# Second layer delayed by one oct in the software pipeline, with a bf16 three-part bias matmul and re-tagged working buffers

A Trainium2 kernel in Tile, reviewed for correctness before it was run.

## The reference

~~~python
import numpy as np
import jax
import jax.numpy as jnp
def _softmax(x, axis=-1):
    return jax.nn.softmax(x, axis=axis)
def _gelu(x):
    return jax.nn.gelu(x, approximate=True)
def _silu(x):
    return jax.nn.silu(x)
def _sigmoid(x):
    return jax.nn.sigmoid(x)
def _layernorm(x, axis=-1, eps=1e-05):
    m = jnp.mean(x, axis=axis, keepdims=True)
    v = jnp.var(x, axis=axis, keepdims=True)
    return (x - m) / jnp.sqrt(v + eps)
def _scatter_add(tgt, idx, src, axis=0):
    return tgt.at[idx].add(src)
def _segment_sum(src, seg, n):
    return jax.ops.segment_sum(src, seg, n)
kernel_name = 'mk_gnn_resnorm_d1_gnn_r8_304728'
def setup_inputs(seed: int=0):
    np.random.seed(seed)
    _w = jnp.asarray
    def _rec_inputs():
        import jax
        import jax.numpy as jnp
        _gk = jax.random.key(seed)
        x = -0.000202 + 1 * jax.random.normal(jax.random.fold_in(_gk, 1), (12500, 64), jnp.float32)
        src = jax.random.randint(jax.random.fold_in(_gk, 2), (400000,), 0, 12500, jnp.int32)
        dst = jax.random.randint(jax.random.fold_in(_gk, 3), (400000,), 0, 12500, jnp.int32)
        _o = jnp.argsort(dst, stable=True)
        src = src[_o]
        dst = dst[_o]
        edge_attr_16 = 0.000196303 + 1.00016 * jax.random.normal(jax.random.fold_in(_gk, 11), (400000, 16), jnp.float32)
        return (x, src, dst, edge_attr_16)
    x, src, dst, edge_attr_16 = _rec_inputs()
    def _L0_gnn_setup():
        import jax, jax.numpy as jnp
        import numpy as np
        N_NODES = 12500
        N_EDGES = 200000
        HIDDEN = 64
        EDGE_DIM = 16
        key = jax.random.key(seed)
        ks = jax.random.split(key, 9)
        x = jax.random.normal(ks[0], (N_NODES, HIDDEN), dtype=jnp.float32)
        edge_index = jax.random.randint(ks[1], (2, N_EDGES), 0, N_NODES, dtype=jnp.int32)
        edge_attr = jax.random.normal(ks[2], (N_EDGES, EDGE_DIM), dtype=jnp.float32)
        s1 = 1.0 / np.sqrt(HIDDEN * 2 + EDGE_DIM)
        s2 = 1.0 / np.sqrt(HIDDEN)
        s3 = 1.0 / np.sqrt(HIDDEN * 2)
        W1 = jax.random.uniform(ks[3], (HIDDEN * 2 + EDGE_DIM, HIDDEN), jnp.float32, -s1, s1)
        b1 = jax.random.uniform(ks[4], (HIDDEN,), jnp.float32, -s1, s1)
        W2 = jax.random.uniform(ks[5], (HIDDEN, HIDDEN), jnp.float32, -s2, s2)
        b2 = jax.random.uniform(ks[6], (HIDDEN,), jnp.float32, -s2, s2)
        W3 = jax.random.uniform(ks[7], (HIDDEN * 2, HIDDEN), jnp.float32, -s3, s3)
        b3 = jax.random.uniform(ks[8], (HIDDEN,), jnp.float32, -s3, s3)
        return {'x': x, 'edge_index': edge_index, 'edge_attr': edge_attr, 'W1': W1, 'b1': b1, 'W2': W2, 'b2': b2, 'W3': W3, 'b3': b3}
    _L0_gnn_all = _L0_gnn_setup()
    _L0_gnn_in = {k: v for k, v in _L0_gnn_all.items() if k in ('W1', 'b1', 'W2', 'b2', 'W3', 'b3')}
    del _L0_gnn_all
    return {'x': x, 'src': src, 'dst': dst, 'edge_attr_16': edge_attr_16, 'L0_gnn_W1': _L0_gnn_in['W1'], 'L0_gnn_b1': _L0_gnn_in['b1'], 'L0_gnn_W2': _L0_gnn_in['W2'], 'L0_gnn_b2': _L0_gnn_in['b2'], 'L0_gnn_W3': _L0_gnn_in['W3'], 'L0_gnn_b3': _L0_gnn_in['b3']}
def reference(x, src, dst, edge_attr_16, L0_gnn_W1, L0_gnn_b1, L0_gnn_W2, L0_gnn_b2, L0_gnn_W3, L0_gnn_b3):
    import jax
    import jax.numpy as jnp
    def _L0_gnn_ref(x, edge_index, edge_attr, W1, b1, W2, b2, W3, b3):
        import jax, jax.numpy as jnp
        import numpy as np
        N_NODES = 12500
        N_EDGES = 200000
        HIDDEN = 64
        EDGE_DIM = 16
        src, dst = (edge_index[0], edge_index[1])
        m_in = jnp.concatenate([x[src], x[dst], edge_attr], axis=-1)
        h = jax.nn.silu(m_in @ W1 + b1)
        messages = jax.nn.silu(h @ W2 + b2)
        agg = jax.ops.segment_sum(messages, dst, num_segments=x.shape[0])
        node_in = jnp.concatenate([x, agg], axis=-1)
        return jax.nn.silu(node_in @ W3 + b3)
    edge_index = jnp.stack([src, dst])
    x = _layernorm(x + _L0_gnn_ref(x, edge_index, edge_attr_16, L0_gnn_W1, L0_gnn_b1, L0_gnn_W2, L0_gnn_b2, L0_gnn_W3, L0_gnn_b3), axis=-1)
    return x
_drawn_inputs = setup_inputs
def setup_inputs(seed=0):
    import zlib
    import numpy as np
    out = dict(_drawn_inputs(seed))
    spreads = {}
    factors = {}
    for name, (base, spread) in spreads.items():
        noise = np.random.default_rng([zlib.crc32(name.encode()), seed]).standard_normal(out[name].shape)
        drawn = base * np.exp(spread * noise) if base else spread * noise
        out[name] = jnp.asarray(drawn.astype(out[name].dtype))
    for name, factor in factors.items():
        out[name] = (out[name] * factor).astype(out[name].dtype)
    return out
~~~

## The kernel before

This version passed the check below.

~~~python
from contextlib import ExitStack
import concourse.bass as bass
import concourse.tile as tile
from concourse import mybir
from concourse.bass import ds
from concourse.masks import make_identity
from concourse._compat import with_exitstack
F32 = mybir.dt.float32
I32 = mybir.dt.int32
AF = mybir.ActivationFunctionType
OP = mybir.AluOpType
AX = mybir.AxisListType
PSUM = bass.MemoryType.PSUM
DRAM = bass.MemoryType.DRAM
ENG = mybir.EngineType
P = 128
G = 4
CT = 24
OT = 8
W = 112
AHEAD = 3
RAW = 12
TABLES = 4
LAG = CT * P // 32
U = 125
NACC = 4
GAHEAD = 2
@with_exitstack
def kernel_body(
    ctx: ExitStack,
    tc: tile.TileContext,
    x: bass.AP,
    xt: bass.AP,
    src_c: bass.AP,
    dst_c: bass.AP,
    dst_row: bass.AP,
    attr_t: bass.AP,
    base: bass.AP,
    w1: bass.AP,
    b1: bass.AP,
    w2: bass.AP,
    b2: bass.AP,
    w3: bass.AP,
    b3: bass.AP,
    out: bass.AP,
    edges: int,
):
    nc = tc.nc
    N, D = x.shape
    const = ctx.enter_context(tc.tile_pool(name="const", bufs=1))
    dram = ctx.enter_context(tc.tile_pool(name="dram", bufs=1, space=DRAM))
    pa = dram.tile([N, D], F32, name="pa")
    badi = const.tile([1, 1], I32, name="badi")
    ident = const.tile([P, P], F32, name="ident")
    make_identity(nc, ident)
    with ExitStack() as inner:
        windows(inner, tc, ident, badi, pa, x, xt, src_c, dst_c, dst_row, attr_t, base, w1, b1, w2, b2, w3, b3, out, edges)
    flag = nc.values_load(badi[0:1, 0:1], min_val=0, max_val=2 * P,
                          skip_runtime_bounds_check_because="a count of partitions")
    with tc.If(flag > 0):
        general(tc, ident, x, xt, src_c, dst_c, dst_row, attr_t, w1, b1, w2, b2, w3, b3, out, edges)
def windows(ctx, tc, ident, badi, pa, x, xt, src_c, dst_c, dst_row, attr_t, base, w1, b1, w2, b2, w3, b3, out, edges):
    nc = tc.nc
    N, D = x.shape
    NP = xt.shape[1]
    A = attr_t.shape[0]
    TILES = edges // P
    NCH = base.shape[1]
    assert W + A == P and N + W <= NP
    const = ctx.enter_context(tc.tile_pool(name="fconst", bufs=1))
    fast = ctx.enter_context(tc.tile_pool(name="fast", bufs=1))
    sc = fast.tile([P, TILES], I32, name="sc")
    nc.sync.dma_start(sc[:, :CT], src_c[:, :CT])
    bi = fast.tile([1, NCH], I32, name="bi")
    nc.sync.dma_start(bi, base)
    dc = fast.tile([P, TILES], I32, name="dc")
    nc.sync.dma_start(dc[:, :CT], dst_c[:, :CT])
    w1ab = const.tile([D, 2, D], F32, name="w1ab")
    nc.sync.dma_start(w1ab, w1[0:2 * D, :].rearrange("(s k) m -> k s m", k=D))
    w1d = const.tile([P, P], F32, name="w1d")
    nc.vector.memset(w1d, 0.0)
    b1s = const.tile([P, 1], F32, name="b1s")
    w2d = const.tile([P, P], F32, name="w2d")
    nc.vector.memset(w2d, 0.0)
    w3s = const.tile([P, D], F32, name="w3s")
    for s in range(2):
        h = slice(s * D, (s + 1) * D)
        nc.scalar.dma_start(w1d[h, h], w1[0:D, :])
        nc.scalar.dma_start(b1s[h, :], b1.rearrange("(k o) -> k o", o=1))
        nc.scalar.dma_start(w2d[h, h], w2)
        nc.scalar.dma_start(w3s[h, :], w3[D:2 * D, :])
    w3x = const.tile([D + 1, D], F32, name="w3x")
    nc.scalar.dma_start(w3x[0:D, :], w3[0:D, :])
    nc.scalar.dma_start(w3x[D:D + 1, :], b3.rearrange("(o k) -> o k", o=1))
    b2r = const.tile([1, OT, D], F32, name="b2r")
    nc.scalar.dma_start(b2r, b2.rearrange("(o i k) -> o i k", o=1, i=1).to_broadcast([1, OT, D]))
    ones = const.tile([1, P], F32, name="ones")
    nc.vector.memset(ones, 1.0)
    onec = const.tile([P, 1], F32, name="onec")
    nc.vector.memset(onec, 1.0)
    zero = const.tile([P, 1], F32, name="zero")
    nc.vector.memset(zero, 0.0)
    pre = ctx.enter_context(tc.tile_pool(name="pre", bufs=2))
    mis = ctx.enter_context(tc.tile_pool(name="mis", bufs=2, space=PSUM))
    XC = 2048
    xqs = {}
    def table(c):
        n = min(4 * P, N - c)
        if c % XC == 0:
            xqs[0] = pre.tile([D, XC], F32, name="xq")
            w = min(XC, NP - c)
            nc.sync.dma_start(xqs[0][:, :w], xt[:, c:c + w])
        ps = mis.tile([P, 4, D], F32, name="mm")
        k = (n + P - 1) // P
        for i in range(k):
            o = c % XC + i * P
            nc.tensor.matmul(ps[:, i, :], xqs[0][:, o:o + P], w1ab[:, 0, :], start=True, stop=True)
        t = pre.tile([P, 4, D], F32, name="t")
        nc.vector.tensor_copy(t[:, :k], ps[:, :k])
        f = n // P
        if f:
            nc.scalar.dma_start(pa[c:c + f * P, :].rearrange("(i p) d -> p i d", p=P), t[:, :f])
        if n % P:
            nc.scalar.dma_start(pa[c + f * P:c + n, :], t[:n % P, f, :])
    agg = fast.tile([P, NP], F32, name="agg")
    bf = fast.tile([1, NCH], F32, name="bf")
    nc.vector.tensor_copy(bf, bi)
    rowi = fast.tile([P, W], I32, name="rowi")
    nc.gpsimd.iota(rowi, pattern=[[1, W]], base=0, channel_multiplier=0)
    row = fast.tile([P, W], F32, name="row")
    nc.vector.tensor_copy(row, rowi)
    coli = fast.tile([P, 1], I32, name="coli")
    nc.gpsimd.iota(coli, pattern=[[0, 1]], base=0, channel_multiplier=1)
    colf = fast.tile([P, 1], F32, name="colf")
    nc.vector.tensor_copy(colf, coli)
    wb = fast.tile([P, NCH], F32, name="wb")
    wps = ctx.enter_context(tc.tile_pool(name="wps", bufs=1, space=PSUM))
    wrow = wps.tile([P, 512], F32, name="wrow")
    wn = wrow[:, 3 * W:3 * W + NCH]
    assert 3 * W + NCH <= 512
    pb = mis.tile([P, NCH], F32, name="mm")
    nc.tensor.matmul(pb, ones, bf, start=True, stop=True)
    nc.vector.tensor_copy(wb, pb)
    nc.vector.tensor_scalar(wn, pb, colf, None, op0=OP.add)
    xw = []
    for k in range(3):
        t = fast.tile([P, D], F32, name=f"xw{k}")
        nc.sync.dma_start(t[W:P, :], w1[2 * D:2 * D + A, :])
        xw.append(t)
    octs = []
    for c in range(NCH):
        t1 = min(TILES, (c + 1) * CT)
        octs += [(c, t, min(OT, t1 - t), t == c * CT, t + OT >= t1) for t in range(c * CT, t1, OT)]
    with tc.tile_pool(name="gat", bufs=AHEAD + 2) as gat, tc.tile_pool(name="hot", bufs=3) as hot, \
            tc.tile_pool(name="work", bufs=2) as work, tc.tile_pool(name="win", bufs=2) as win, \
            tc.tile_pool(name="ps1", bufs=2, space=PSUM) as ps1, \
            tc.tile_pool(name="ps2", bufs=2, space=PSUM) as ps2, \
            tc.tile_pool(name="psa", bufs=1, space=PSUM) as psa, \
            tc.tile_pool(name="nx", bufs=2) as nx, tc.tile_pool(name="nv", bufs=1) as nv:
        got, loaded, made = {}, {}, {}
        winrow, winreg = {}, {}
        sums = psa.tile([P, 2, W], F32, name="pg")
        def gather(o):
            c, t0, n, first, last = octs[o]
            ga = gat.tile([P, OT, D], F32, name="ga")
            if n % 2:
                nc.vector.memset(ga[:, n, :], 0.0)
            for i in range(n):
                nc.gpsimd.indirect_dma_start(
                    out=ga[:, i, :], out_offset=None, in_=x if o < RAW else pa[:, :],
                    in_offset=bass.IndirectOffsetOnAxis(ap=sc[:, t0 + i:t0 + i + 1], axis=0))
            got[o] = ga
        def window(c):
            regs = nc.values_load(bi[0:1, c:c + 1], engines=(ENG.SP, ENG.DVE), min_val=0, max_val=N - 1,
                                  skip_runtime_bounds_check_because="dst names a node")
            winreg[c] = regs
            xr = win.tile([D, W], F32, name="xr")
            nc.sync.dma_start(xr, xt[:, ds(regs, W)])
            pw = mis.tile([P, D], F32, name="mm")
            nc.tensor.matmul(pw[0:W, :], xr, w1ab[:, 1, :], start=True, stop=True)
            nc.vector.tensor_copy(xw[c % 3][0:W, :], pw[0:W, :])
            r = wrow[:, c % 3 * W:(c % 3 + 1) * W]
            nc.vector.tensor_scalar(r, row, wb[:, c:c + 1], None, op0=OP.add)
            winrow[c] = r
        def load(o):
            c, t0, n, first, last = octs[o]
            n2 = n + n % 2
            e = slice(t0 * P, (t0 + n2) * P)
            dr = hot.tile([W, OT * P], I32, name="dr")
            nc.sync.dma_start(dr[:, :n2 * P], dst_row[:, e].to_broadcast([W, n2 * P]))
            oh = hot.tile([P, OT * P], F32, name="oh")
            nc.sync.dma_start(oh[W:P, :n2 * P], attr_t[:, e])
            loaded[o] = dr, oh
        def first_layer(o):
            c, t0, n, first, last = octs[o]
            n2 = n + n % 2
            k = n2 // 2
            ga = got.pop(o)
            dr, oh = loaded.pop(o)
            nc.vector.tensor_tensor(oh[0:W, :n2 * P], dr[:, :n2 * P], wn[0:W, c:c + 1].to_broadcast([W, n2 * P]),
                                    op=OP.is_equal)
            eh = hot.tile([P, OT, W], F32, name="eh")
            nc.vector.tensor_tensor(eh[:, :n], winrow[c][:, None, :].to_broadcast([P, n, W]),
                                    dc[:, t0:t0 + n, None].to_broadcast([P, n, W]), op=OP.is_equal)
            p1 = ps1.tile([P, OT // 2, P], F32, name="p1")
            ohv = oh.rearrange("p (i s e) -> p s i e", s=2, e=P)
            for s in range(2):
                nc.tensor.matmul(p1[s * D:(s + 1) * D, :k], xw[c % 3], ohv[:, s, :k], start=True, stop=False,
                                 skip_group_check=True)
            if o < RAW:
                pt = mis.tile([P, OT // 2, P], F32, name="mm")
                for i in range(k):
                    nc.tensor.matmul(pt[:, i, :], ga[:, 2 * i:2 * i + 2, :].rearrange("p s d -> p (s d)"), ident,
                                     start=True, stop=True)
                xg = work.tile([P, OT // 2, P], F32, name="xg")
                nc.vector.tensor_copy(xg[:, :k], pt[:, :k])
                nc.tensor.matmul(p1[:, :k], w1d, xg[:, :k], start=False, stop=True, skip_group_check=True)
            for i in range(k if o >= RAW else 0):
                nc.tensor.matmul(p1[:, i, :], ga[:, 2 * i:2 * i + 2, :].rearrange("p s d -> p (s d)"), ident,
                                 start=False, stop=(i == k - 1), skip_group_check=True)
            h = work.tile([P, OT // 2, P], F32, name="h")
            nc.scalar.activation(h[:, :k], p1[:, :k], AF.Silu, bias=b1s)
            made[o] = h, eh
        def second_layer(o):
            c, t0, n, first, last = octs[o]
            n2 = n + n % 2
            k = n2 // 2
            h, eh = made.pop(o)
            p2 = ps2.tile([P, OT, D], F32, name="p2")
            nc.tensor.matmul(p2[:, :n2, :], ones, b2r[:, :n2, :], start=True, stop=False, skip_group_check=True)
            for i in range(k):
                nc.tensor.matmul(p2[:, 2 * i:2 * i + 2, :].rearrange("p s d -> p (s d)"), h[:, i, :], w2d,
                                 start=False, stop=(i == k - 1), skip_group_check=True)
            m = work.tile([P, OT, D], F32, name="m")
            nc.scalar.activation(m[:, :n2], p2[:, :n2], AF.Silu)
            made[o] = m, eh
        def add_up(o):
            c, t0, n, first, last = octs[o]
            m, eh = made.pop(o)
            pg = sums[:, c % 2, :]
            for i in range(n):
                s = i % 2
                nc.tensor.matmul(pg[s * D:(s + 1) * D, :], m[:, i, :], eh[:, i, :],
                                 start=(first and i < 2), stop=(last and i >= n - 2), skip_group_check=True)
            if last:
                a = agg[:, ds(winreg[c], W)]
                nc.vector.tensor_tensor(a, a, pg, op=OP.add)
        groups = [(c, min(G * P, N - c)) for c in range(0, N, G * P)]
        NG = len(groups)
        v = nv.tile([P, NG, G, D], F32, name="v")
        mv = nv.tile([P, NG * G, 2], F32, name="mv")
        rstd = nv.tile([P, NG * G], F32, name="rstd")
        eps = nv.tile([P, 1], F32, name="eps")
        xo = [nv.tile([D + 1, G * P], F32, name=f"xo{k}") for k in range(2)]
        def node(q):
            c, n = groups[q]
            p = n // G
            assert p * G == n
            xa = nx.tile([P, G, D], F32, name="xa")
            nc.sync.dma_start(xa[:p], x[c:c + n, :].rearrange("(p i) d -> p i d", i=G))
            xc = xo[q % 2]
            nc.sync.dma_start(xc[0:D, :n], xt[:, c:c + n])
            po = mis.tile([P, G, D], F32, name="mm")
            av = agg[:, c:c + n].rearrange("k (p i) -> k i p", i=G)
            xv = xc[:, :n].rearrange("k (p i) -> k i p", i=G)
            for i in range(G):
                nc.tensor.matmul(po[:p, i, :], xv[:, i], w3x, start=True, stop=False)
                nc.tensor.matmul(po[:p, i, :], av[:, i], w3s, start=False, stop=True)
            z = nx.tile([P, G, D], F32, name="z")
            nc.scalar.activation(z[:p], po[:p], AF.Silu)
            nc.vector.tensor_add(v[:p, q], xa[:p], z[:p])
            st = nx.tile([P, G, 6], F32, name="st")
            for i in range(G):
                nc.vector.bn_stats(st[:p, i, :], v[:p, q, i, :])
                nc.vector.bn_aggr(mv[:p, q * G + i, :], st[:p, i, :])
        def roots(q0, q1):
            r = rstd[:, q0 * G:q1 * G]
            nc.scalar.activation(r, mv[:, q0 * G:q1 * G, 1], AF.Sqrt, bias=eps)
            nc.vector.reciprocal(r, r)
        def store(q):
            c, n = groups[q]
            p = n // G
            for i in range(G):
                j = q * G + i
                nc.vector.tensor_scalar(v[:p, q, i, :], v[:p, q, i, :], mv[:p, j, 0:1], rstd[:p, j:j + 1],
                                        op0=OP.subtract, op1=OP.mult)
            nc.sync.dma_start(out[c:c + n, :].rearrange("(p i) d -> p i d", i=G), v[:p, q])
        STEP = CT * P * N // edges
        due = [-(-(c + n + LAG) // STEP) for c, n in groups]
        RB = 6
        todo = {}
        for q in range(NG):
            if due[q] < NCH:
                todo.setdefault(due[q], []).append(lambda q=q: node(q))
                if q % RB == RB - 1:
                    todo[due[q]].append(lambda q=q: roots(q - RB + 1, q + 1))
                    for r in range(RB):
                        at = min(due[q] + 1 + r // 2, NCH - 1)
                        todo.setdefault(at, []).append(lambda g=q - RB + 1 + r: store(g))
        early = sum(d < NCH for d in due)
        rest = early - early % RB
        NO = len(octs)
        for o in range(min(AHEAD, NO)):
            gather(o)
        window(0)
        load(0)
        load(1)
        tables = list(range(0, N, 4 * P))
        per = -(-len(tables) // TABLES)
        for o in range(NO):
            for c in tables[o * per:(o + 1) * per]:
                table(c)
            if o == 0:
                nc.sync.dma_start(sc[:, CT:], src_c[:, CT:])
                nc.sync.dma_start(dc[:, CT:], dst_c[:, CT:])
            if o == 0:
                for k in range(0, NP, 2048):
                    n = min(2048, NP - k)
                    nc.scalar.activation(agg[:, k:k + n], zero.to_broadcast([P, n]), AF.Copy)
            if o == RAW:
                nc.vector.memset(mv, 1.0)
                nc.vector.memset(eps, 1e-5)
                for t in xo:
                    nc.vector.memset(t[D:D + 1, :], 1.0)
            if o + AHEAD < NO:
                gather(o + AHEAD)
            if o + 2 < NO:
                load(o + 2)
            if o + 2 < NO and octs[o + 2][3]:
                window(octs[o + 2][0])
            first_layer(o)
            if o:
                add_up(o - 1)
            if octs[o][3]:
                for f in todo.get(octs[o][0], []):
                    f()
            second_layer(o)
        off = nv.tile([P, TILES], F32, name="off")
        full = (TILES // CT) * CT
        nc.vector.tensor_tensor(off[:, :full].rearrange("p (c t) -> p c t", t=CT),
                                dc[:, :full].rearrange("p (c t) -> p c t", t=CT),
                                wb[:, :full // CT, None].to_broadcast([P, full // CT, CT]), op=OP.subtract)
        if full < TILES:
            nc.vector.tensor_scalar(off[:, full:], dc[:, full:], wb[:, NCH - 1:NCH], None, op0=OP.subtract)
        evi = nv.tile([P, NCH], I32, name="evi")
        nc.gpsimd.iota(evi, pattern=[[STEP, NCH]], base=0, channel_multiplier=0)
        lag = nv.tile([P, NCH], F32, name="lag")
        nc.vector.tensor_tensor(lag, evi, wb, op=OP.subtract)
        lim = nv.tile([P, 3], F32, name="lim")
        nc.vector.tensor_reduce(lim[:, 0:1], off, AX.X, OP.min)
        nc.vector.tensor_reduce(lim[:, 1:2], off, AX.X, OP.max)
        nc.vector.tensor_reduce(lim[:, 2:3], lag, AX.X, OP.max)
        bad = nv.tile([P, 3], F32, name="bad")
        nc.vector.tensor_scalar(bad[:, 0:1], lim[:, 0:1], 0.0, None, op0=OP.is_lt)
        nc.vector.tensor_scalar(bad[:, 1:2], lim[:, 1:2], float(W - 1), None, op0=OP.is_gt)
        nc.vector.tensor_scalar(bad[:, 2:3], lim[:, 2:3], float(LAG), None, op0=OP.is_gt)
        pc = mis.tile([1, 3], F32, name="mm")
        nc.tensor.matmul(pc, onec, bad, start=True, stop=True)
        bs = nv.tile([1, 1], F32, name="bs")
        nc.vector.tensor_reduce(bs, pc, AX.X, OP.add)
        nc.vector.tensor_copy(badi, bs)
        add_up(NO - 1)
        for q in range(early, NG):
            node(q)
        roots(rest, NG)
        for q in range(rest, NG):
            store(q)
@with_exitstack
def general(ctx, tc, ident, x, xt, src_c, dst_c, dst_row, attr_t, w1, b1, w2, b2, w3, b3, out, edges):
    nc = tc.nc
    N, D = x.shape
    A = attr_t.shape[0]
    turns = edges // (U * P)
    assert turns * U * P == edges
    ROWS = N + P
    dram = ctx.enter_context(tc.tile_pool(name="gdram", bufs=1, space=DRAM))
    const = ctx.enter_context(tc.tile_pool(name="gconst", bufs=1))
    pa = dram.tile([N, D], F32, name="gpa")
    pb = dram.tile([N, D], F32, name="gpb")
    accs = [dram.tile([ROWS, D], F32, name=f"acc{k}") for k in range(NACC)]
    w1ab = const.tile([D, 2, D], F32, name="gw1ab")
    nc.sync.dma_start(w1ab, w1[0:2 * D, :].rearrange("(s k) m -> k s m", k=D))
    w1c = const.tile([A, D], F32, name="w1c")
    nc.sync.dma_start(w1c, w1[2 * D:2 * D + A, :])
    b1c = const.tile([D, 1], F32, name="b1c")
    nc.sync.dma_start(b1c, b1.rearrange("(k o) -> k o", o=1))
    w2b = const.tile([D + 1, D], F32, name="w2b")
    nc.sync.dma_start(w2b[0:D, :], w2)
    nc.sync.dma_start(w2b[D:D + 1, :], b2.rearrange("(o k) -> o k", o=1))
    w3x = const.tile([D, D], F32, name="gw3x")
    nc.sync.dma_start(w3x, w3[0:D, :])
    w3b = const.tile([D + 1, D], F32, name="w3b")
    nc.sync.dma_start(w3b[0:D, :], w3[D:2 * D, :])
    nc.sync.dma_start(w3b[D:D + 1, :], b3.rearrange("(o k) -> o k", o=1))
    before = const.tile([P, P], F32, name="before")
    col = const.tile([P, P], I32, name="col")
    nc.gpsimd.iota(col, pattern=[[1, P]], base=0, channel_multiplier=-1)
    nc.vector.tensor_scalar(before, col, 0.0, None, op0=OP.is_lt)
    spare = const.tile([P, 1], F32, name="spare")
    sparei = const.tile([P, 1], I32, name="sparei")
    nc.gpsimd.iota(sparei, pattern=[[0, 1]], base=N, channel_multiplier=1)
    nc.vector.tensor_copy(spare, sparei)
    ht = []
    for k in range(3):
        h = const.tile([D + 1, G * P], F32, name=f"ht{k}")
        nc.vector.memset(h[D:D + 1, :], 1.0)
        ht.append(h)
    node_groups = [(c, min(G * P, N - c)) for c in range(0, N, G * P)]
    def tiles(c, n):
        return [(i, min(P, n - i * P)) for i in range((n + P - 1) // P)]
    with tc.tile_pool(name="gpre", bufs=3) as pre, tc.tile_pool(name="zero", bufs=1) as zp, \
            tc.tile_pool(name="gpre_ps", bufs=4, space=PSUM) as pps:
        width = ROWS * D // P
        assert width * P == ROWS * D
        zero = zp.tile([P, width], F32, name="zero")
        nc.gpsimd.memset(zero, 0.0)
        for a in accs:
            nc.scalar.dma_start(bass.AP(tensor=a.tensor, offset=a.offset, ap=[[width, P], [1, width]]), zero)
        for c, n in node_groups:
            xc = pre.tile([D, G * P], F32, name="gxc")
            nc.sync.dma_start(xc[:, :n], xt[:, c:c + n])
            ps = pps.tile([P, G, 2 * D], F32, name="gps")
            t = pre.tile([P, G, 2 * D], F32, name="gt")
            for i, p in tiles(c, n):
                nc.tensor.matmul(ps[:p, i, :], xc[:, i * P:i * P + p], w1ab.rearrange("k s m -> k (s m)"),
                                 start=True, stop=True)
                nc.vector.tensor_copy(t[:p, i], ps[:p, i])
                r = slice(c + i * P, c + i * P + p)
                nc.sync.dma_start(pa[r, :], t[:p, i, :D])
                nc.sync.dma_start(pb[r, :], t[:p, i, D:])
    groups = [(t, min(G, U - t)) for t in range(0, U, G)]
    with tc.tile_pool(name="turn", bufs=1) as turn, tc.tile_pool(name="ggat", bufs=GAHEAD + 2) as gat, \
            tc.tile_pool(name="gwork", bufs=2) as work, tc.tile_pool(name="sums", bufs=3) as sums, \
            tc.tile_pool(name="gps1", bufs=2, space=PSUM) as ps1, \
            tc.tile_pool(name="gps2", bufs=2, space=PSUM) as ps2, \
            tc.tile_pool(name="gps3", bufs=2, space=PSUM) as ps3:
        with tc.For_i(0, turns, 1) as it:
            si = turn.tile([P, U], I32, name="si")
            nc.sync.dma_start(si, src_c[:, ds(it * U, U)])
            di = turn.tile([P, U], I32, name="di")
            nc.sync.dma_start(di, dst_c[:, ds(it * U, U)])
            df = turn.tile([P, U], F32, name="df")
            nc.vector.tensor_copy(df, di)
            off = turn.tile([P, U], F32, name="goff")
            nc.vector.tensor_scalar(off, df, spare, -1.0, op0=OP.subtract, op1=OP.mult)
            got, done = {}, {}
            def gather(g):
                t0, n = groups[g]
                ga = gat.tile([P, G, D], F32, name="gga")
                gb = gat.tile([P, G, D], F32, name="gb")
                for i in range(n):
                    for o, table, ix in ((ga, pa, si), (gb, pb, di)):
                        nc.gpsimd.indirect_dma_start(
                            out=o[:, i, :], out_offset=None, in_=table[:, :],
                            in_offset=bass.IndirectOffsetOnAxis(ap=ix[:, t0 + i:t0 + i + 1], axis=0))
                at = gat.tile([A, G * P], F32, name="at")
                e = it * (U * P) + t0 * P
                nc.sync.dma_start(at[:, :n * P], attr_t[:, ds(e, n * P)])
                dr = gat.tile([P, G * P], I32, name="gdr")
                nc.sync.dma_start(dr[:, :n * P], dst_row[:, ds(e, n * P)].to_broadcast([P, n * P]))
                got[g] = ga, gb, at, dr
            def compute(g):
                t0, n = groups[g]
                ga, gb, at, dr = got.pop(g)
                w = n * P
                same = work.tile([P, G, P], F32, name="same")
                nc.vector.tensor_tensor(same[:, :n], dr.rearrange("p (g e) -> p g e", g=G)[:, :n],
                                        df[:, t0:t0 + n, None].to_broadcast([P, n, P]), op=OP.is_equal)
                earlier = work.tile([P, G, P], F32, name="earlier")
                nc.vector.tensor_tensor(earlier[:, :n], same[:, :n],
                                        before[:, None, :].to_broadcast([P, n, P]), op=OP.mult)
                cnt = work.tile([P, G], F32, name="cnt")
                nc.vector.tensor_reduce(cnt[:, :n], earlier[:, :n], AX.X, OP.add)
                move = work.tile([P, G], F32, name="move")
                nc.vector.scalar_tensor_tensor(move[:, :n], cnt[:, :n], 0.0, off[:, t0:t0 + n],
                                               op0=OP.is_gt, op1=OP.mult)
                ix = sums.tile([P, G], I32, name="ix")
                nc.vector.tensor_tensor(ix[:, :n], move[:, :n], df[:, t0:t0 + n], op=OP.add)
                p1 = ps1.tile([D, G * P], F32, name="gp1")
                nc.tensor.matmul(p1[:, :w], w1c, at[:, :w], start=True, stop=False, skip_group_check=True)
                for i in range(n):
                    c = slice(i * P, (i + 1) * P)
                    nc.tensor.matmul(p1[:, c], ga[:, i, :], ident, start=False, stop=False, skip_group_check=True)
                    nc.tensor.matmul(p1[:, c], gb[:, i, :], ident, start=False, stop=(i == n - 1),
                                     skip_group_check=True)
                h = ht[g % len(ht)]
                nc.scalar.activation(h[0:D, :w], p1[:, :w], AF.Silu, bias=b1c)
                p2 = ps2.tile([P, G, D], F32, name="gp2")
                for i in range(n):
                    nc.tensor.matmul(p2[:, i, :], h[:, i * P:(i + 1) * P], w2b, start=True, stop=True)
                m = work.tile([P, G, D], F32, name="gm")
                nc.scalar.activation(m[:, :n], p2[:, :n], AF.Silu)
                p3 = ps3.tile([P, G, D], F32, name="p3")
                for i in range(n):
                    nc.tensor.matmul(p3[:, i, :], same[:, i, :], m[:, i, :], start=True, stop=True)
                s = sums.tile([P, G, D], F32, name="s")
                nc.scalar.copy(s[:, :n], p3[:, :n])
                done[g] = s, ix
            def scatter(g):
                t0, n = groups[g]
                s, ix = done.pop(g)
                for i in range(n):
                    nc.gpsimd.indirect_dma_start(
                        out=accs[(t0 + i) % NACC][:, :],
                        out_offset=bass.IndirectOffsetOnAxis(ap=ix[:, i:i + 1], axis=0),
                        in_=s[:, i, :], in_offset=None, compute_op=OP.add)
            for g in range(min(GAHEAD, len(groups))):
                gather(g)
            for g in range(len(groups)):
                if g + GAHEAD < len(groups):
                    gather(g + GAHEAD)
                compute(g)
                if g:
                    scatter(g - 1)
            scatter(len(groups) - 1)
    with tc.tile_pool(name="ld", bufs=3) as ld, tc.tile_pool(name="nw", bufs=3) as nw, \
            tc.tile_pool(name="np1", bufs=3, space=PSUM) as np1, \
            tc.tile_pool(name="np2", bufs=3, space=PSUM) as np2:
        NG = len(node_groups)
        v = const.tile([P, NG, G, D], F32, name="gv")
        mv = const.tile([P, NG * G, 2], F32, name="gmv")
        nc.vector.memset(mv, 1.0)
        for k, (c, n) in enumerate(node_groups):
            xc = ld.tile([D, G * P], F32, name="gxn")
            nc.sync.dma_start(xc[:, :n], xt[:, c:c + n])
            pt = np1.tile([D, G * P], F32, name="pt")
            po = np2.tile([P, G, D], F32, name="gpo")
            h = ht[k % len(ht)]
            for i, p in tiles(c, n):
                r = slice(c + i * P, c + i * P + p)
                parts = []
                for q in range(NACC):
                    a = ld.tile([P, D], F32, name=f"a{q}")
                    nc.sync.dma_start(a[:p], accs[q][r, :])
                    parts.append(a)
                for q in range(1, NACC):
                    nc.vector.tensor_add(parts[0][:p], parts[0][:p], parts[q][:p])
                e = slice(i * P, i * P + p)
                nc.tensor.transpose(pt[:, e], parts[0][:p, :], ident[:p, :p])
                nc.scalar.copy(h[0:D, e], pt[:, e])
                nc.tensor.matmul(po[:p, i, :], xc[:, e], w3x, start=True, stop=False)
                nc.tensor.matmul(po[:p, i, :], h[:, e], w3b, start=False, stop=True)
                z = nw.tile([P, D], F32, name="gz")
                nc.scalar.activation(z[:p], po[:p, i], AF.Silu)
                nc.scalar.dma_start(v[:p, k, i, :], x[r, :])
                nc.vector.tensor_add(v[:p, k, i, :], v[:p, k, i, :], z[:p])
                st = nw.tile([P, 6], F32, name="gst")
                nc.vector.bn_stats(st[:p], v[:p, k, i, :])
                nc.vector.bn_aggr(mv[:p, k * G + i, :], st[:p])
        rstd = const.tile([P, NG * G], F32, name="grstd")
        eps = const.tile([P, 1], F32, name="geps")
        nc.vector.memset(eps, 1e-5)
        nc.scalar.activation(rstd, mv[:, :, 1], AF.Sqrt, bias=eps)
        nc.vector.reciprocal(rstd, rstd)
        for k, (c, n) in enumerate(node_groups):
            for i, p in tiles(c, n):
                j = k * G + i
                nc.vector.tensor_scalar(v[:p, k, i, :], v[:p, k, i, :], mv[:p, j, 0:1], rstd[:p, j:j + 1],
                                        op0=OP.subtract, op1=OP.mult)
                nc.sync.dma_start(out[c + i * P:c + i * P + p, :], v[:p, k, i, :])
def kernel(x, src, dst, edge_attr_16, L0_gnn_W1, L0_gnn_b1, L0_gnn_W2, L0_gnn_b2, L0_gnn_W3, L0_gnn_b3):
    import numpy as np
    import concourse.bacc as bacc
    from concourse.bass_utils import run_bass_kernel_spmd
    x = np.ascontiguousarray(x)
    n, d = x.shape
    e, a = edge_attr_16.shape
    tiles = e // P
    assert tiles * P == e
    pad = (tiles % 2) * P
    dst = np.asarray(dst)
    arrays = {
        "x": x,
        "xt": np.concatenate([x, np.zeros((P, d), x.dtype)]).T,
        "src_c": np.asarray(src).reshape(tiles, P).T,
        "dst_c": dst.reshape(tiles, P).T,
        "dst_row": np.concatenate([dst, np.full(pad, -1, dst.dtype)])[None],
        "attr_t": np.concatenate([np.asarray(edge_attr_16), np.zeros((pad, a), x.dtype)]).T,
        "base": dst[::CT * P][None],
        "w1": L0_gnn_W1, "b1": L0_gnn_b1, "w2": L0_gnn_W2, "b2": L0_gnn_b2, "w3": L0_gnn_W3, "b3": L0_gnn_b3,
    }
    arrays = {f"in_{k}": np.ascontiguousarray(v) for k, v in arrays.items()}
    nc = bacc.Bacc("TRN2", target_bir_lowering=False, num_devices=1)
    args = [nc.dram_tensor(k, v.shape, mybir.dt.from_np(v.dtype), kind="ExternalInput").ap() for k, v in arrays.items()]
    args.append(nc.dram_tensor("out_0", (n, d), F32, kind="ExternalOutput").ap())
    with tile.TileContext(nc) as tc:
        kernel_body(tc, *args, e)
    r = run_bass_kernel_spmd(nc, [arrays], core_ids=[0])
    return r.results[0]["out_0"]
~~~

## The change

The change deepens the software pipeline of the windowed edge path. In each trip the tensor engine runs the first layer of oct `o`, the aggregation of oct `o - 2` and the second layer of oct `o - 1`, so the second layer no longer waits on an activation issued in the same trip. The fp32 bias matmul of the second layer becomes one bf16 matmul with K=3, with `b2` split into three bf16 parts that sum back to its fp32 value. `eh` gets its own four-slot pool, `xg` shares the slots of `m` to pay for it, and the raw-gather phase is extended from 12 to 14 octs.

~~~diff
--- before.py
+++ after.py
@@ -5,8 +5,9 @@
 from concourse.bass import ds
 from concourse.masks import make_identity
 from concourse._compat import with_exitstack
 F32 = mybir.dt.float32
+BF16 = mybir.dt.bfloat16
 I32 = mybir.dt.int32
 AF = mybir.ActivationFunctionType
 OP = mybir.AluOpType
 AX = mybir.AxisListType
@@ -18,9 +19,9 @@
 CT = 24
 OT = 8
 W = 112
 AHEAD = 3
-RAW = 12
+RAW = 14
 TABLES = 4
 LAG = CT * P // 32
 U = 125
 NACC = 4
@@ -91,10 +92,21 @@
         nc.scalar.dma_start(w3s[h, :], w3[D:2 * D, :])
     w3x = const.tile([D + 1, D], F32, name="w3x")
     nc.scalar.dma_start(w3x[0:D, :], w3[0:D, :])
     nc.scalar.dma_start(w3x[D:D + 1, :], b3.rearrange("(o k) -> o k", o=1))
-    b2r = const.tile([1, OT, D], F32, name="b2r")
-    nc.scalar.dma_start(b2r, b2.rearrange("(o i k) -> o i k", o=1, i=1).to_broadcast([1, OT, D]))
+    left = const.tile([1, D], F32, name="left")
+    nc.scalar.dma_start(left, b2.rearrange("(o k) -> o k", o=1))
+    b2p = const.tile([3, D], BF16, name="b2p")
+    for s in range(3):
+        part = const.tile([1, D], BF16, name=f"part{s}")
+        nc.vector.tensor_copy(part, left)
+        if s < 2:
+            nc.vector.tensor_tensor(left, left, part, op=OP.subtract)
+        nc.scalar.dma_start(b2p[s:s + 1, :], part)
+    b2r = const.tile([3, OT, D], BF16, name="b2r")
+    nc.vector.tensor_copy(b2r, b2p[:, None, :].to_broadcast([3, OT, D]))
+    one3 = const.tile([3, P], BF16, name="one3")
+    nc.vector.memset(one3, 1.0)
     ones = const.tile([1, P], F32, name="ones")
     nc.vector.memset(ones, 1.0)
     onec = const.tile([P, 1], F32, name="onec")
     nc.vector.memset(onec, 1.0)
@@ -151,8 +163,9 @@
     for c in range(NCH):
         t1 = min(TILES, (c + 1) * CT)
         octs += [(c, t, min(OT, t1 - t), t == c * CT, t + OT >= t1) for t in range(c * CT, t1, OT)]
     with tc.tile_pool(name="gat", bufs=AHEAD + 2) as gat, tc.tile_pool(name="hot", bufs=3) as hot, \
+            tc.tile_pool(name="ehp", bufs=4) as ehp, \
             tc.tile_pool(name="work", bufs=2) as work, tc.tile_pool(name="win", bufs=2) as win, \
             tc.tile_pool(name="ps1", bufs=2, space=PSUM) as ps1, \
             tc.tile_pool(name="ps2", bufs=2, space=PSUM) as ps2, \
             tc.tile_pool(name="psa", bufs=1, space=PSUM) as psa, \
@@ -198,9 +211,9 @@
             ga = got.pop(o)
             dr, oh = loaded.pop(o)
             nc.vector.tensor_tensor(oh[0:W, :n2 * P], dr[:, :n2 * P], wn[0:W, c:c + 1].to_broadcast([W, n2 * P]),
                                     op=OP.is_equal)
-            eh = hot.tile([P, OT, W], F32, name="eh")
+            eh = ehp.tile([P, OT, W], F32, name="eh")
             nc.vector.tensor_tensor(eh[:, :n], winrow[c][:, None, :].to_broadcast([P, n, W]),
                                     dc[:, t0:t0 + n, None].to_broadcast([P, n, W]), op=OP.is_equal)
             p1 = ps1.tile([P, OT // 2, P], F32, name="p1")
             ohv = oh.rearrange("p (i s e) -> p s i e", s=2, e=P)
@@ -211,9 +224,9 @@
                 pt = mis.tile([P, OT // 2, P], F32, name="mm")
                 for i in range(k):
                     nc.tensor.matmul(pt[:, i, :], ga[:, 2 * i:2 * i + 2, :].rearrange("p s d -> p (s d)"), ident,
                                      start=True, stop=True)
-                xg = work.tile([P, OT // 2, P], F32, name="xg")
+                xg = work.tile([P, OT // 2, P], F32, name="m")
                 nc.vector.tensor_copy(xg[:, :k], pt[:, :k])
                 nc.tensor.matmul(p1[:, :k], w1d, xg[:, :k], start=False, stop=True, skip_group_check=True)
             for i in range(k if o >= RAW else 0):
                 nc.tensor.matmul(p1[:, i, :], ga[:, 2 * i:2 * i + 2, :].rearrange("p s d -> p (s d)"), ident,
@@ -226,9 +239,9 @@
             n2 = n + n % 2
             k = n2 // 2
             h, eh = made.pop(o)
             p2 = ps2.tile([P, OT, D], F32, name="p2")
-            nc.tensor.matmul(p2[:, :n2, :], ones, b2r[:, :n2, :], start=True, stop=False, skip_group_check=True)
+            nc.tensor.matmul(p2[:, :n2, :], one3, b2r[:, :n2, :], start=True, stop=False, skip_group_check=True)
             for i in range(k):
                 nc.tensor.matmul(p2[:, 2 * i:2 * i + 2, :].rearrange("p s d -> p (s d)"), h[:, i, :], w2d,
                                  start=False, stop=(i == k - 1), skip_group_check=True)
             m = work.tile([P, OT, D], F32, name="m")
@@ -325,17 +338,18 @@
             if o + AHEAD < NO:
                 gather(o + AHEAD)
             if o + 2 < NO:
                 load(o + 2)
+            first_layer(o)
             if o + 2 < NO and octs[o + 2][3]:
                 window(octs[o + 2][0])
-            first_layer(o)
-            if o:
-                add_up(o - 1)
-            if octs[o][3]:
-                for f in todo.get(octs[o][0], []):
+            if o >= 2:
+                add_up(o - 2)
+            if o >= 1 and octs[o - 1][3]:
+                for f in todo.get(octs[o - 1][0], []):
                     f()
-            second_layer(o)
+            if o >= 1:
+                second_layer(o - 1)
         off = nv.tile([P, TILES], F32, name="off")
         full = (TILES // CT) * CT
         nc.vector.tensor_tensor(off[:, :full].rearrange("p (c t) -> p c t", t=CT),
                                 dc[:, :full].rearrange("p (c t) -> p c t", t=CT),
@@ -358,8 +372,13 @@
         nc.tensor.matmul(pc, onec, bad, start=True, stop=True)
         bs = nv.tile([1, 1], F32, name="bs")
         nc.vector.tensor_reduce(bs, pc, AX.X, OP.add)
         nc.vector.tensor_copy(badi, bs)
+        add_up(NO - 2)
+        if octs[NO - 1][3]:
+            for f in todo.get(octs[NO - 1][0], []):
+                f()
+        second_layer(NO - 1)
         add_up(NO - 1)
         for q in range(early, NG):
             node(q)
         roots(rest, NG)
~~~

## The check

The check is the build for the chip, then a run in the instruction-level simulator with its race detector on. The run must end, and the outputs must be finite and agree with the reference within bounds. The ways it can end:

A. it passes
B. a data race: two accesses to the same memory (SBUF, PSUM or DRAM) that nothing orders, a PSUM bank conflict among them
C. a semaphore race: a wait that different increments can meet, or an increment or clear that is not ordered with a wait and can change what the wait sees
D. deadlock or hang: instructions wait on each other for ever, whether the build finds the cycle, the simulator stops, or the run times out
E. NaN or inf turns up in an output or on the way
F. wrong values: finite, but they differ from the reference by more than the check allows
G. a read of memory that was never written or still holds another tile's data, or an access out of bounds
H. the build refuses the kernel: no space, an operand or instruction that the hardware rules do not allow, or a check of the builder such as low-precision accumulation
I. the chip stops the program with an error

## The review, before the run

Sizes: `TILES` = 3125, `NCH` = 131, three octs per chunk, and a last chunk of one oct with n = 5. So `NO` = 391 and `octs[390]` is both first and last.

**Pipeline bookkeeping.** Trip `o` runs `first_layer(o)`, `add_up(o - 2)`, the todo list, then `second_layer(o - 1)`. `made[o]` goes from `(h, eh)` to `(m, eh)` to popped, each once. After trip 390, oct 389 holds `m` and oct 390 holds `h`. The tail runs `add_up(389)`, the todo list of chunk 130, `second_layer(390)` and `add_up(390)`, so no oct is lost or taken twice.

**Node updates against `agg`.** The list of chunk d runs when `octs[o - 1]` is the first oct of d, right after `add_up(3d - 1)`, the last oct of chunk d-1. That is the old guarantee. `due` is 7 for q = 0 and 129 for q = 23. The stores of q = 18..23 land on chunk 130, which the tail covers. Group 24 has `due` 132 and stays in the final loop.

**Slots.**
- `h`, 2 slots: at `first_layer(o)` only `h(o-1)` is live. Safe.
- `eh`, 4 slots: `eh(o-1)` and `eh(o-2)` are live when `eh(o)` is written, so 3 are needed. Safe.
- Tag "m", 2 slots, now shared with `xg`: the write order is xg0, xg1, m0, xg2, m1, xg3 and so on. At `xg(o)` only `m(o-2)` is live. `add_up(o-2)` precedes `m(o-1)` in the code, and `xg(o)` dies at its own `w1d` matmul. No wait points forward. The switch at o = 14 (xg13, m12, m13, m14) also closes.
- `dr`, `oh`, `ga`, `p1` and `p2` keep their distances.

**Window buffers.** `window` now follows `first_layer(o)` but still runs two trips before its chunk. `xw[c % 3]` and `wrow` were last read by chunk c-3. `winreg` now has three values live on the vector engine, because `window(c+2)` precedes the closing `add_up` of chunk c in trip 3c+4. They are distinct loaded values, kept per chunk in the dict.

**PSUM.** There are eight banks: mis 2, wps 1, ps1 2, ps2 2, psa 1. The Trainium skill's page on PSUM says a starting matmul clears the written bits of its whole bank in the quadrants it touches. `sums` holds two chunks in one bank, but `add_up` still runs in oct order, so chunk c is complete before chunk c+1 starts. In p2 the bias matmul starts the full region and every later matmul accumulates.

**Bias split, the place that deserves the least trust.** `one3` and `b2r` are both bf16, so no matmul mixes operand types, and the sum lands in fp32 PSUM. Three 8-bit significands reproduce the 24 bits of fp32, so numerics hold. `part` to `b2p` is bf16 to bf16, hence no cast on the scalar queue; the skill's DMA page reserves casts for GpSimd. All three rows of `b2p` are written before `b2r` is copied from it. Each `part{s}` has its own slot, so no DMA source is overwritten. `tensor_tensor(left, left, part)` mixes input dtypes, as `dr` against `wn` already did. No reduction or accumulation writes bf16.

**Space.** `eh` adds 3584 bytes per partition and dropping `xg` frees 4096. `b2r` shrinks by 1024, and `left`, `b2p`, the parts and `one3` add 1024. The net is 512 bytes less. Tags follow `name`: the many "mm" tiles fit in two banks only if that is so.

**RAW = 14.** Both `gather` and `first_layer` test `o < RAW`. Tables are written in trips 0 to 3, and the first gather from `pa` is issued in trip 11. The memsets of `mv`, `eps` and the ones rows of `xo` run at trip 14, and the first node runs at trip 22.

**Uninitialised reads.** The odd last oct still zeroes `ga[:, n, :]`, writes `m[:, :6]` and reads five.

A 90%, B 2%, C 1%, D 2%, E 0.5%, F 1.5%, G 1%, H 2%, I 0%.

Forecast: A

## The result

The version passed the check. It also gave the right result on a Trainium2 chip.

## An earlier try

An earlier version of this change produced NaN or inf:

~~~text
output 0 (12500, 64): relative error nan (under 2e-2 is asked for); farthest at (9216, 0): nan for -0.3961646258831024; 196608 of 800000 elements are not finite
~~~

From that version to this one:

~~~diff
--- before.py
+++ after.py
@@ -374,6 +374,9 @@
         nc.vector.tensor_reduce(bs, pc, AX.X, OP.add)
         nc.vector.tensor_copy(badi, bs)
         add_up(NO - 2)
+        if octs[NO - 1][3]:
+            for f in todo.get(octs[NO - 1][0], []):
+                f()
         second_layer(NO - 1)
         add_up(NO - 1)
         for q in range(early, NG):
~~~

## Which parts matter

Each of these was run through the same check:

- the change without its part at lines 230 to 230 (from `nc.tensor.matmul(p2[:, :n2, :], ones, b2r[:, :n2, :], start=True, stop`) of the kernel before: was refused by the build ("AssertionError: matmul contraction dimension (K) mismatch: lhsT has 1, rhs has 3 /   line 606, in kernel: kernel_body(tc, *args, e) /   line 58, in kernel_body: windows(inner, tc, ident, badi, pa, x, xt, src_c, dst_c, dst_row, attr_t, base, w1, b1, w2, b2, w3, b3, out, edges)")

## Why

**The tail of the pipeline.** This is the riskiest place, and the earlier try decides it. In the loop the node lists now run one trip late, under `if o >= 1 and octs[o - 1][3]:`. There are 391 octs. `octs[390]` is the first and only oct of chunk 130, so its list would need a trip 391 that does not exist.

The code clamps late stores with `at = min(due[q] + 1 + r // 2, NCH - 1)`. `STEP` and `LAG` are both 96, so `due[23]` is (12288 + 96) / 96 = 129. All six stores of groups 18 to 23 then land on chunk 130, four of them by the clamp.

The earlier try lacked the tail lines `if octs[NO - 1][3]:` and the loop after it. Those six groups are rows 9216 to 12287, which is 3072 rows of 64, or 196608 elements. That is exactly the reported count, and the reported place (9216, 0) is the first of them. Those rows of `out` were never written, and the simulator fills unwritten memory with NaN. Adding only these three lines made the check pass.

The same report shows that `general` did not run in that try, because it would have written every row of `out`. The flag computation is the same in the final version.

**Node reads of `agg`.** Chunk d-1 reaches `agg` only in `add_up(3d - 1)`, under `if last:`. In trip 3d + 1, `add_up(o - 2)` is that call and stands before the list of chunk d. Keeping the old test on `octs[o]` would have run the list in trip 3d, before that addition. Nodes whose edges fall in chunk d-1 could then have got finite but wrong sums (not run).

**Order in `sums`.** Both chunk halves share one bank, and only the first two matmuls of a chunk use `start`. `add_up` is still called in oct order, so a chunk is finished before the next one clears the written bits. Interleaving two chunks would have let one chunk's start turn the other's next addition into an overwrite; that follows from the Trainium skill's page on PSUM (not run).

**Slots.** When `first_layer(o)` writes `xg` under the name "m", only `m(o-2)` is live in the two slots, and `xg(o)` is dead after its `w1d` matmul. `m(o-1)` follows `add_up(o - 2)`. Delaying `add_up` by one more trip would leave two live `m` tiles at that write, so `xg` would wait for a reader placed later in the code (not run). `eh` needs three slots and has four.

**The bias.** `one3` is [3, P] and `b2r` is [3, OT, D], both bf16, so contraction size and dtype agree. Leaving the old `ones` in the matmul was refused: "matmul contraction dimension (K) mismatch: lhsT has 1, rhs has 3". The parts are made by rounding and then subtracting the rounded part, which leaves what was rounded off for the next one, so three of them can carry the 24 significant bits of `b2`. Their sum lands in fp32 PSUM, where `start=True` covers all of `p2[:, :n2, :]` before the accumulating matmuls.

**What is not settled.** The output bound is 2e-2, so the pass does not show that three parts were needed. No run shows that four `eh` slots were needed, that `RAW = 14` was needed, or that the kernel became faster.

## On a chip

By that PSUM page the PSUM written bits persist from earlier kernels on a chip; here each accumulation begins with a starting matmul, and the reported chip run gave the right result. A store that is left out shows as NaN only because the simulator fills unwritten memory; what such rows of `out` would hold on a chip is shown by nothing above.

## The review in hindsight

The forecast was right. The step that decided it was counting the delayed node lists to the end: "The stores of q = 18..23 land on chunk 130, which the tail covers." These are exactly the six groups that the earlier try lost, so the review checked the one hole that an earlier version of this change is known to have had. The count of `NO` = 391, with `octs[390]` both first and last, is what made that possible.

The ordering argument for `agg` and the slot counts for `m` and `xg` also hold when counted again.

One flaw is in the ranking. The review called the bias split "the place that deserves the least trust". The runs show the old `ones` beside the new `b2r` refused at build time, while the missing tail lines showed only in the output; a wrong split was not run. The tail was the place where an earlier version did fail, although the review did check it.

## What to carry to other kernels

When a stage of a software pipeline is moved one trip later, list everything that hangs on the trip index, side work such as node updates and stores included, and count out which items fall past the last trip. Each needs its own line in the tail, in the same order as in the loop. Clamped schedules such as `min(..., NCH - 1)` deserve a special look, since they pile work onto exactly the last index. When an output has non-finite elements, divide their count and first position by the tile size: here that named the missing stores.
